# A change to a kernel

A Trainium2 kernel in raw Bass. Each change is traced through the code before it is run; then its result is given, and at the end why.

## The inputs

From the reference program:

~~~python
kernel_name = 'mk_vit_tower_d1_tok_img1024_r4_3a5fec'
~~~

The reference program's inputs, by name, type and shape:

~~~text
x: float32 [32, 3, 96, 96]
L0_tok_W_lin: float32 [256, 768]
L0_tok_b_lin: float32 [256]
L0_tok_class_token: float32 [1, 1, 256]
L0_tok_position_embeddings: float32 [1, 37, 256]
L0_attn_Wq: float32 [256, 256]
L0_attn_Wk: float32 [256, 256]
L0_attn_Wv: float32 [256, 256]
L0_attn_Wc: float32 [256, 256]
L0_ffn_w1: float32 [1024, 256]
L0_ffn_conv_w: float32 [1024, 1, 3]
L0_ffn_conv_b: float32 [1024]
L0_ffn_w2: float32 [256, 1024]
~~~

## The kernel

This version passes the check below. Parts that the changes do not touch are left out, as marked.

~~~python
import concourse.bass as bass
from concourse import mybir
from contextlib import ExitStack
def vit_tower(nc: bass.Bass, x, w_lin, b_lin, cls, pos, wq, wk, wv, wc, w1, conv_w, conv_b, w2, out):
    fp32 = mybir.dt.float32
    fp32r = mybir.dt.float32r
    bf16 = mybir.dt.bfloat16
    ALU = mybir.AluOpType
    ACT = mybir.ActivationFunctionType
    AX = mybir.AxisListType
    P = 128
    B, C, H, W = x.shape
    D, F = w_lin.shape
    HID = w1.shape[0]
    PS = 16
    HP, WP = H // PS, W // PS
    L = HP * WP + 1
    KF = F // P
    KD = D // P
    KH = HID // P
    HB = 16
    NHALF = B // HB
    GI = 8
    G = B // GI
    T = GI * L
    TI = P // L
    TILES = [(i * L, min(TI, GI - i) * L) for i in range(0, GI, TI)]
    NT = len(TILES)
    R = TI * L
    EPS_LN, EPS_K, EPS_Q = 1e-5, 1e-6, 1e-5
    ROUND = 1.5 * 2.0 ** 23
    QMAX = 127.0
    BANK = 512
    NPAIR = 4
    def step_uses(g):
        use = []
        if g < G:
            use += [("hnT", g), ("k", g)]
        if g >= 2:
            use += [("scale", g - 2)]
        if g < G:
            use += [("v", g), ("q", g)]
        if g == 0:
            use += [("x", 1, k) for k in range(KF)] + [("w1T",)]
        if 1 <= g <= G:
            use += [("xqT", g - 1)]
        if g + 1 < G:
            use += [("emb01", g + 1)]
        if g >= 2:
            use += [("f2_01", g - 2), ("f2_2", g - 2)]
        if 1 <= g <= G:
            use += [("f1", g - 1, 0), ("f1", g - 1, 1)]
        if g + 1 < G:
            use += [("emb2", g + 1)]
        if 1 <= g <= G:
            use += [("f1", g - 1, 2)]
        if g < G:
            use += [("wc01", g), ("wc2", g)]
        if g == 0:
            use += [("w2T",)]
        if 1 <= g <= G:
            use += [("f1", g - 1, 3)]
        return use
    ring = [("lin", 0), ("lin", 1)] + [("x", 0, k) for k in range(KF)] + [("emb01", 0), ("emb2", 0), ("wsum",)]
    ring += [u for g in range(G + 2) for u in step_uses(g)]
    pair_of = {key: n % NPAIR for n, key in enumerate(ring)}
    before = {key: ring[n - NPAIR] for n, key in enumerate(ring) if n >= NPAIR}
    with ExitStack() as ctx:
        def sb(name, shape, dt=fp32):
            return ctx.enter_context(nc.sbuf_tensor(name, shape, dt))
        def sem(name):
            return ctx.enter_context(nc.semaphore(name))
        x_sb = sb("x_sb", [HB * HP, C, PS * W])
        x_r = sb("x_r", [HB * HP, C, WP, PS * PS])
# ... lines 75 to 78 left out
        w2q = sb("w2q", [P, KD, HID], bf16)
        w1T = sb("w1T", [P, KD, KH, P], fp32r)
        w2T = sb("w2T", [P, KH, D], bf16)
        cw_sb = sb("cw_sb", [P, KH, 3])
# ... lines 83 to 87 left out
        ones = sb("ones", [P, P])
        image_start = sb("image_start", [P, KD * T])
        minus_half = sb("minus_half", [P, NT])
        wabs = sb("wabs", [P, 2])
        wmean = sb("wmean", [P, 2])
        wscale = sb("wscale", [P, 2])
        wstep = sb("wstep", [P, 2])
# ... lines 95 to 103 left out
        hnT = sb("hnT", [P, KD, T])
        k_sb = sb("k_sb", [P, KD, T])
        kv_sb = sb("kv_sb", [P, KD, T])
        ksum = sb("ksum", [P, KD, T])
        kvsum = sb("kvsum", [P, KD, T])
        krec = sb("krec", [P, KD, T])
# ... lines 110 to 114 left out
        var2 = sb("var2", [R, NT])
        rstd2 = sb("rstd2", [R, NT])
        cen = sb("cen", [R, NT, D])
        cmax = sb("cmax", [R, NT])
        amax1 = sb("amax1", [R, NT])
        step1 = sb("step1", [R, NT])
        inv1 = sb("inv1", [R, NT])
        fac1 = sb("fac1", [R, NT])
        qr = sb("qr", [R, NT, D])
        xq = sb("xq", [R, NT, D])
# ... lines 125 to 127 left out
        act_h = sb("act_h", [P, KH, T])
# ... lines 129 to 134 left out
        s_row = sb("s_row", [P, T])
        z = sb("z", [P, KH, T])
        w1_sb = z[:, :, :].rearrange("p k t -> p (k t)")[:, :KH * D]
        w2_sb = y[:, :, :].rearrange("p k t -> p (k t)")[:, :KD * HID]
        q2 = sb("q2", [P, KH, T], bf16)
        pairs = [ctx.enter_context(nc.psum_tensor(f"pair{i}", [P, 2, BANK], fp32)) for i in range(NPAIR)]
        def pair(key):
            return pairs[pair_of[key]]
        x_in = [[sem(f"x_in{h}_{c}") for c in range(C)] for h in range(NHALF)]
        lin_in, attn_w_in, wc_in, w1_in, w2_in, conv_in = (sem(n) for n in (
            "lin_in", "attn_w_in", "wc_in", "w1_in", "w2_in", "conv_in"))
# ... lines 146 to 150 left out
        w1r_d, w2r_d, w1q_ok, w2q_ok, w1T_ps, w1T_ok, w2T_ps, w2T_ok = (sem(n) for n in (
            "w1r_d", "w2r_d", "w1q_ok", "w2q_ok", "w1T_ps", "w1T_ok", "w2T_ps", "w2T_ok"))
        x_ps, emb_ps, hnT_ps, k_ps, v_ps, q_ps, wc_ps, xqT_ps, f1_ps, max_ps, row_ps, f2_ps = (sem(n) for n in (
            "x_ps", "emb_ps", "hnT_ps", "k_ps", "v_ps", "q_ps", "wc_ps", "xqT_ps", "f1_ps", "max_ps", "row_ps",
            "f2_ps"))
        patches_ok, xT_ok, h1_ok, st1_ok, mv1_ok, var1_ok, rstd1_ok, hn_ok, hnT_ok = (sem(n) for n in (
            "patches_ok", "xT_ok", "h1_ok", "st1_ok", "mv1_ok", "var1_ok", "rstd1_ok", "hn_ok", "hnT_ok"))
        k_ok, kv_ok, keps_ok, ksum_ok, kvsum_ok, krec_ok, mix_ok, tq_ok, o_ok = (sem(n) for n in (
            "k_ok", "kv_ok", "keps_ok", "ksum_ok", "kvsum_ok", "krec_ok", "mix_ok", "tq_ok", "o_ok"))
        h2_ok, st2_ok, mv2_ok, var2_ok, rstd2_ok, cen_ok, cmax_ok, am1_ok, amc1_ok, inv1_ok, fac1_ok = (
            sem(n) for n in ("h2_ok", "st2_ok", "mv2_ok", "var2_ok", "rstd2_ok", "cen_ok", "cmax_ok", "am1_ok",
                             "amc1_ok", "inv1_ok", "fac1_ok"))
        qr_ok, xq_ok, hi_ok, lo_ok = (sem(n) for n in ("qr_ok", "xq_ok", "hi_ok", "lo_ok"))
        tap1_ok, tap0_ok, conv_ok, silu_ok, hmax_ok, am2_ok, amc2_ok, inv2_ok, step2_ok, rep_ok, row_ok = (
            sem(n) for n in ("tap1_ok", "tap0_ok", "conv_ok", "silu_ok", "hmax_ok", "am2_ok", "amc2_ok", "inv2_ok",
                             "step2_ok", "rep_ok", "row_ok"))
        z_ok, q2_ok, out_ok, mv_init = sem("z_ok"), sem("q2_ok"), sem("out_ok"), sem("mv_init")
        def emptied(key):
            what, n = key[0], (key[1] if len(key) > 1 else 0)
            return {
                "lin": (lin_ok, n + 1), "x": (xT_ok, n * KF + key[-1] + 1 if what == "x" else 0),
# ... lines 172 to 175 left out
                "f1": (conv_ok, n * (KH // 2) + key[-1] + 1 if what == "f1" else 0), "scale": (row_ok, n + 1),
                "f2_01": (out_ok, n * NT + 2), "f2_2": (out_ok, n * NT + NT),
            }[what]
        x_v = x.rearrange("b c (hp p) w -> c b hp (p w)", p=PS)
        xT_v = xT[:, :, :].rearrange("p k (b l) -> p k b l", l=L)
        out_v = out.rearrange("b l d -> (b l) d")
        block = ctx.enter_context(nc.Block())
# ... lines 183 to 212 left out
        def _(pool):
# ... lines 214 to 218 left out
            pool.wait_ge(ident_ok, 1)
            nc.gpsimd.tensor_copy(ident_b[:, :], ident[:, :]).then_inc(identb_ok, 1)
            nc.gpsimd.memset(ones[:, :], 1.0).then_inc(ones_ok, 1)
            nc.gpsimd.memset(minus_half[:, :], -0.5).then_inc(small_ok, 1)
            nc.gpsimd.memset(image_start[:, :], 1.0).then_inc(start_z, 1)
            pool.wait_ge(start_z, 1)
            nc.gpsimd.memset(image_start[:, :].rearrange("p (i l) -> p i l", l=L)[:, :, 0], 0.0).then_inc(start_ok, 1)
# ... lines 226 to 229 left out
            def inv_root(var, rstd, var_ok, rstd_ok, g):
                pool.wait_ge(var_ok, g + 1)
                nc.gpsimd.tensor_tensor(rstd[:, :], var[:, :], minus_half[:R, :], ALU.pow).then_inc(rstd_ok, 1)
            def scale_hidden(f):
                pool.wait_ge(row_ok, f + 1)
                for i in range(KH // 2):
                    if f >= 1:
                        pool.wait_ge(q2_ok, 4 * (f - 1) + i + 1)
                    nc.gpsimd.tensor_tensor(z[:, 2 * i:2 * i + 2, :], act_h[:, 2 * i:2 * i + 2, :],
                                            s_row[:, :].unsqueeze(1).to_broadcast([P, 2, T]),
                                            ALU.mult).then_inc(z_ok, 1)
# ... lines 241 to 246 left out
                                        ALU.add).then_inc(r_d, 1)
                pool.wait_ge(r_d, 1)
                nc.gpsimd.tensor_scalar(w_sb[:, :], w_sb[:, :], -ROUND, 1.0, ALU.add, ALU.mult).then_inc(r_d, 1)
            for g in range(G + 2):
                if 1 <= g <= G:
                    inv_root(var2, rstd2, var2_ok, rstd2_ok, g - 1)
                if g >= 2:
                    scale_hidden(g - 2)
                if g + 1 < G:
                    inv_root(var1, rstd1, var1_ok, rstd1_ok, g + 1)
        @block.tensor
        def _(pe):
            def take(key):
                if key in before:
                    pe.wait_ge(*emptied(before[key]))
                return pair(key)
# ... lines 263 to 273 left out
            def transpose_x(half):
                for k in range(KF):
                    c, f0 = k // 2, (k % 2) * P
                    pe.wait_ge(patches_ok, half * C + c + 1)
                    ps = take(("x", half, k))
                    n = HB * HP
                    for wp in range(WP):
                        at = (wp % 3) * n
                        last = nc.tensor.transpose(ps[:, wp // 3, at:at + n], x_r[:, c, wp, f0:f0 + P], ident[:n, :n])
                    last.then_inc(x_ps, 1)
            def embed(g, j):
                t0, n = TILES[j]
                pe.wait_ge(xT_ok, KF * (g * GI // HB + 1))
                ps = take(("emb01" if j == 0 else "emb2", g)) if j != 1 else pair(("emb01", g))
                for k in range(KF):
                    last = nc.tensor.matmul(ps[:n, j % 2, :D], xT[:, k, g * T + t0:g * T + t0 + n], linT[:, k, :],
                                            start=(k == 0), stop=(k == KF - 1))
                last.then_inc(emb_ps, 1)
            def to_channels(g, key, src, src_ok, signal):
                ps = take((key, g))
                for j, (t0, n) in enumerate(TILES):
                    pe.wait_ge(src_ok, g * NT + j + 1)
                    for d in range(KD):
                        last = nc.tensor.transpose(ps[:, d, t0:t0 + n], src[:n, j, d * P:(d + 1) * P], ident[:n, :n])
                last.then_inc(signal, 1)
            def project(g, key, w_sb, signal):
                ps = take((key, g))
                pe.wait_ge(hnT_ok, g + 1)
                for e in range(KD):
                    for d in range(KD):
                        last = nc.tensor.matmul(ps[:, e, :T], w_sb[:, d, e * P:(e + 1) * P], hnT[:, d, :],
                                                start=(d == 0), stop=(d == KD - 1))
                last.then_inc(signal, 1)
# ... lines 307 to 315 left out
            def ffn_up(f, i):
                if i == 0:
                    pe.wait_ge(lo_ok, f + 1)
                    pe.wait_ge(w1T_ok, 1)
                ps = take(("f1", f, i))
                for b in range(2):
                    n = 0
                    for part in (xq_hi, xq_lo):
                        for d in range(KD):
                            last = nc.tensor.matmul(ps[:, b, :T], w1T[:, d, 2 * i + b, :], part[:, d, :],
                                                    start=(n == 0), stop=(n == 2 * KD - 1))
                            n += 1
                last.then_inc(f1_ps, 1)
# ... lines 329 to 340 left out
            def ffn_down(f):
                pe.wait_ge(q2_ok, KH // 2 * (f + 1))
                pe.wait_ge(w2T_ok, 1)
                for j, (t0, n) in enumerate(TILES):
                    if j != 1:
                        ps = take(("f2_01" if j == 0 else "f2_2", f))
                    for k in range(KH):
                        last = nc.tensor.matmul(ps[:n, j % 2, :D], q2[:, k, t0:t0 + n], w2T[:, k, :],
                                                start=(k == 0), stop=(k == KH - 1))
                    last.then_inc(f2_ps, 1)
# ... lines 351 to 355 left out
            def transpose_up_weights():
                pe.wait_ge(identb_ok, 1)
                pe.wait_ge(w1q_ok, 1)
                ps = take(("w1T",))[:, :, :].bitcast(bf16)
                for d in range(KD):
                    for k in range(KH):
                        last = nc.tensor.transpose(ps[:, d, k * P:(k + 1) * P], w1q[:, k, d * P:(d + 1) * P],
                                                   ident_b[:, :])
                last.then_inc(w1T_ps, 1)
            def transpose_down_weights():
                pe.wait_ge(w2q_ok, 1)
                ps = take(("w2T",))[:, :, :].bitcast(bf16)
                w2v = w2q[:, :, :].rearrange("p d (c k) -> p d k c", k=KH)
                for k in range(KH):
                    for d in range(KD):
                        at = (k % 4) * D + d * P
                        last = nc.tensor.transpose(ps[:, k // 4, at:at + P], w2v[:, d, k, :], ident_b[:, :])
                last.then_inc(w2T_ps, 1)
# ... lines 374 to 376 left out
            for j in range(NT):
                embed(0, j)
            weight_sum()
            for g in range(G + 2):
                f, e = g - 1, g - 2
                if g == 0:
                    pe.wait_ge(attn_w_in, 48)
                if g < G:
                    to_channels(g, "hnT", hn, hn_ok, hnT_ps)
                    project(g, "k", wk_sb, k_ps)
# ... lines 387 to 391 left out
                    ffn_row(e)
                if g < G:
                    project(g, "q", wq_sb, q_ps)
                if g == 0:
                    transpose_x(1)
                    transpose_up_weights()
                if 0 <= f < G:
                    to_channels(f, "xqT", xq, xq_ok, xqT_ps)
                if g + 1 < G:
                    embed(g + 1, 0)
                if e >= 0:
                    ffn_down(e)
                if 0 <= f < G:
                    ffn_up(f, 0)
                if g + 1 < G:
                    embed(g + 1, 1)
                if 0 <= f < G:
                    ffn_up(f, 1)
                if g + 1 < G:
                    embed(g + 1, 2)
                if 0 <= f < G:
                    ffn_up(f, 2)
                if g == 0:
                    pe.wait_ge(wc_in, 16)
                if g < G:
                    attn_out(g)
                if g == 0:
                    transpose_down_weights()
                if 0 <= f < G:
                    ffn_up(f, 3)
        @block.scalar
        def _(act):
# ... lines 424 to 430 left out
            def collect_x(half):
                for k in range(KF):
                    act.wait_ge(x_ps, half * KF + k + 1)
                    n = HB * HP
                    for b in range(2):
                        dst = xT_v[:, k, half * HB:(half + 1) * HB, 1:].rearrange("p b (hp wp) -> p wp b hp", wp=WP)
                        last = nc.scalar.copy(dst[:, 3 * b:3 * b + 3],
                                              pair(("x", half, k))[:, b, :3 * n].rearrange(
                                                  "p (w b h) -> p w b h", w=3, b=HB))
                    last.then_inc(xT_ok, 1)
# ... lines 441 to 450 left out
                if g >= 1:
                    act.wait_ge(o_ok, g)
                nc.scalar.activation(tq[:, :, :], pair(("q", g))[:, :, :T], ACT.Tanh, scale=0.5).then_inc(tq_ok, 1)
            def conv_middle(f, i):
                act.wait_ge(f1_ps, f * (KH // 2) + i + 1)
                if f >= 1:
                    act.wait_ge(silu_ok, (f - 1) * (KH // 2) + i + 1)
                for b in range(2):
                    k = 2 * i + b
                    nc.scalar.activation(y[:, k, :], pair(("f1", f, i))[:, b, :T], ACT.Identity, bias=cb_sb[:, k:k + 1],
                                         scale=cw_sb[:, k, 1:2]).then_inc(tap1_ok, 1)
            def silu(f, i):
                act.wait_ge(conv_ok, f * (KH // 2) + i + 1)
                if f >= 1:
                    act.wait_ge(z_ok, (f - 1) * (KH // 2) + i + 1)
                    act.wait_ge(hmax_ok, f)
                nc.scalar.activation(act_h[:, 2 * i:2 * i + 2, :], y[:, 2 * i:2 * i + 2, :],
                                     ACT.Silu).then_inc(silu_ok, 1)
# ... lines 469 to 481 left out
                nc.scalar.copy(xq_hi[:, :, :], pair(("xqT", g))[:, :, :T]).then_inc(hi_ok, 1)
            collect_x(0)
            weight_sums()
            for g in range(G + 2):
                f, e = g - 1, g - 2
                if g < G:
                    if g >= 1:
                        act.wait_ge(q_ps, g)
                    evacuate(("hnT", g), hnT_ps, g + 1, hnT[:, :, :], hnT_ok)
                    keys_exp(g)
                if e >= 0:
                    scale_row(e)
                if g < G:
                    query_tanh(g)
                if g == 0:
                    collect_x(1)
                    act.wait_ge(w1T_ps, 1)
                    nc.scalar.copy(w1T[:, :, :, :].rearrange("p d k c -> p d (k c)"),
                                   pair(("w1T",))[:, :, :].bitcast(bf16)).then_inc(w1T_ok, 1)
                    act.wait_ge(w2T_ps, 1)
                    nc.scalar.copy(w2T[:, :, :].rearrange("p (a b) d -> p a (b d)", a=2),
                                   pair(("w2T",))[:, :, :].bitcast(bf16)).then_inc(w2T_ok, 1)
                    act.wait_ge(conv_in, 32)
                if 0 <= f < G:
                    collect_hi(f)
                    for i in range(KH // 2):
                        conv_middle(f, i)
                    for i in range(KH // 2):
                        silu(f, i)
        @block.vector
        def _(dve):
            def regroup(half):
                for c in range(C):
                    dve.wait_ge(x_in[half][c], 16)
                    if half >= 1:
                        dve.wait_ge(x_ps, (half - 1) * KF + (c + 1) * KF // C)
                    nc.vector.tensor_copy(x_r[:, c, :, :].rearrange("r w (p q) -> r w p q", q=PS),
                                          x_sb[:, c, :].rearrange("r (p w q) -> r w p q", p=PS, q=PS)).then_inc(
                                              patches_ok, 1)
            def embed_add(g, j):
                    t0, n = TILES[j]
                    if g >= 2:
                        dve.wait_ge(h2_ok, (g - 1) * NT)
                    dve.wait_ge(emb_ps, g * NT + j + 1)
                    ps = pair(("emb01" if j < 2 else "emb2", g))
                    nc.vector.tensor_tensor(h1[:n, g % 2, j, :], ps[:n, j % 2, :D], pos_sb[:n, :], ALU.add).then_inc(h1_ok, 1)
# ... lines 528 to 547 left out
                first = k_sb[:, :, :].rearrange("p d (i l) -> p d i l", l=L)[:, :, :, 0]
                dve.wait_ge(kv_ok, g + 1)
                nc.vector.tensor_scalar(first, first, EPS_K, None, ALU.add).then_inc(keps_ok, 1)
            def running_mean(g):
                dve.wait_ge(start_ok, 1)
                dve.wait_ge(keps_ok, g + 1)
                nc.vector.tensor_tensor_scan(ksum[:, :, :].rearrange("p d t -> p (d t)"), image_start[:, :],
                                             k_sb[:, :, :].rearrange("p d t -> p (d t)"), 0.0, ALU.mult,
                                             ALU.add).then_inc(ksum_ok, 1)
                nc.vector.tensor_tensor_scan(kvsum[:, :, :].rearrange("p d t -> p (d t)"), image_start[:, :],
                                             kv_sb[:, :, :].rearrange("p d t -> p (d t)"), 0.0, ALU.mult,
                                             ALU.add).then_inc(kvsum_ok, 1)
                dve.wait_ge(ksum_ok, g + 1)
                nc.vector.reciprocal(krec[:, :, :], ksum[:, :, :]).then_inc(krec_ok, 1)
                dve.wait_ge(krec_ok, g + 1)
                dve.wait_ge(kvsum_ok, g + 1)
                nc.vector.tensor_tensor(mix[:, :, :], kvsum[:, :, :], krec[:, :, :], ALU.mult).then_inc(mix_ok, 1)
                dve.wait_ge(mix_ok, g + 1)
                dve.wait_ge(tq_ok, g + 1)
                if g >= 1:
                    dve.wait_ge(wc_ps, g * NT)
                nc.vector.scalar_tensor_tensor(o_t[:, :, :].rearrange("p d t -> p (d t)"),
                                               tq[:, :, :].rearrange("p d t -> p (d t)"), 1.0,
                                               mix[:, :, :].rearrange("p d t -> p (d t)"), ALU.add,
                                               ALU.mult).then_inc(o_ok, 1)
# ... lines 573 to 578 left out
                    nc.vector.scalar_tensor_tensor(h2[:n, g % 2, j, :], ps[:n, j % 2, :D], 0.5, h1[:n, g % 2, j, :], ALU.mult,
                                                   ALU.add).then_inc(h2_ok, 1)
            def token_scales(g):
                for j, (t0, n) in enumerate(TILES):
                    nc.vector.tensor_scalar(cen[:n, j, :], h2[:n, g % 2, j, :], mv2[:n, j, 0:1], None,
                                            ALU.subtract).then_inc(cen_ok, 1)
                for j, (t0, n) in enumerate(TILES):
                    dve.wait_ge(cen_ok, g * NT + j + 1)
                    nc.vector.tensor_reduce(cmax[:n, j:j + 1], cen[:n, j, :], AX.X, ALU.max,
                                            apply_absolute_value=True).then_inc(cmax_ok, 1)
                dve.wait_ge(rstd2_ok, g + 1)
                dve.wait_ge(cmax_ok, g * NT + NT)
                nc.vector.tensor_tensor(amax1[:, :], cmax[:, :], rstd2[:, :], ALU.mult).then_inc(am1_ok, 1)
                dve.wait_ge(am1_ok, g + 1)
                nc.vector.tensor_scalar(step1[:, :], amax1[:, :], EPS_Q, 1.0 / QMAX, ALU.max, ALU.mult).then_inc(amc1_ok, 1)
                dve.wait_ge(amc1_ok, g + 1)
                nc.vector.reciprocal(inv1[:, :], step1[:, :]).then_inc(inv1_ok, 1)
                dve.wait_ge(inv1_ok, g + 1)
                nc.vector.tensor_tensor(fac1[:, :], inv1[:, :], rstd2[:, :], ALU.mult)
                nc.vector.tensor_scalar(step1[:, :], step1[:, :], wmean[:R, 0:1], None, ALU.mult).then_inc(fac1_ok, 1)
            def quantise_tokens(g):
                dve.wait_ge(fac1_ok, g + 1)
                if g >= 1:
                    dve.wait_ge(xqT_ps, g)
                for j, (t0, n) in enumerate(TILES):
                    nc.vector.tensor_scalar(qr[:n, j, :], cen[:n, j, :], fac1[:n, j:j + 1], ROUND, ALU.mult,
                                            ALU.add).then_inc(qr_ok, 1)
                for j, (t0, n) in enumerate(TILES):
                    dve.wait_ge(qr_ok, g * NT + j + 1)
                    nc.vector.tensor_scalar(xq[:n, j, :], qr[:n, j, :], ROUND, step1[:n, j:j + 1], ALU.subtract,
                                            ALU.mult).then_inc(xq_ok, 1)
            def collect_lo(g):
                dve.wait_ge(hi_ok, g + 1)
                nc.vector.tensor_tensor(xq_lo[:, :, :], pair(("xqT", g))[:, :, :T], xq_hi[:, :, :].bitcast(fp32),
                                        ALU.subtract).then_inc(lo_ok, 1)
            def conv_sides(f, i):
                ps = pair(("f1", f, i))
                yv = y[:, :, :].rearrange("p k (i l) -> p k i l", l=L)
                for b in range(2):
                    k, v = 2 * i + b, ps[:, b, :T].rearrange("p (i l) -> p i l", l=L)
                    dve.wait_ge(tap1_ok, f * KH + k + 1)
                    nc.vector.scalar_tensor_tensor(yv[:, k, :, 1:], v[:, :, :L - 1], cw_sb[:, k, 0:1], yv[:, k, :, 1:],
                                                   ALU.mult, ALU.add).then_inc(tap0_ok, 1)
                for b in range(2):
                    k, v = 2 * i + b, ps[:, b, :T].rearrange("p (i l) -> p i l", l=L)
                    dve.wait_ge(tap0_ok, f * KH + k + 1)
                    last = nc.vector.scalar_tensor_tensor(yv[:, k, :, :L - 1], v[:, :, 1:], cw_sb[:, k, 2:3],
                                                          yv[:, k, :, :L - 1], ALU.mult, ALU.add)
                last.then_inc(conv_ok, 1)
            def hidden_max(f):
                dve.wait_ge(silu_ok, (f + 1) * (KH // 2))
                if f >= 1:
                    dve.wait_ge(max_ps, f)
                nc.vector.tensor_reduce(hmax[:, :], act_h[:, :, :].rearrange("p k t -> p t k"), AX.X, ALU.max,
                                        apply_absolute_value=True).then_inc(hmax_ok, 1)
# ... lines 634 to 644 left out
                dve.wait_ge(inv2_ok, f + 1)
                nc.vector.tensor_copy(s_rep[:, :, :], inv2[:, :].unsqueeze(2).to_broadcast([R, NT, P])).then_inc(rep_ok, 1)
            def quantise_hidden(f):
                for i in range(KH // 2):
                    dve.wait_ge(z_ok, f * (KH // 2) + i + 1)
                    if f >= 1:
                        dve.wait_ge(f2_ps, f * NT)
                    nc.vector.tensor_scalar(q2[:, 2 * i:2 * i + 2, :], z[:, 2 * i:2 * i + 2, :], ROUND, ROUND, ALU.add,
                                            ALU.subtract).then_inc(q2_ok, 1)
            def finish(f):
                dve.wait_ge(step2_ok, f + 1)
                for j, (t0, n) in enumerate(TILES):
                    dve.wait_ge(f2_ps, f * NT + j + 1)
                    if f >= 2:
                        dve.wait_ge(stored[f % 2], 16 * NT * (f // 2))
                    ps = pair(("f2_01" if j < 2 else "f2_2", f))
                    nc.vector.scalar_tensor_tensor(o_sb[:n, f % 2, j, :], ps[:n, j % 2, :D], step2[:n, j:j + 1],
                                                   h2[:n, f % 2, j, :], ALU.mult, ALU.add).then_inc(out_ok, 1)
# ... lines 663 to 667 left out
            def first_moments(g):
                moments(g, h1, h1_ok, stats, mv, var1, st1_ok, mv1_ok, var1_ok)
            def second_moments(g):
                moments(g, h2, h2_ok, stats2, mv2, var2, st2_ok, mv2_ok, var2_ok)
            def clip_weights(w_sb, wqq, r_d, ok):
                dve.wait_ge(r_d, 2)
                nc.vector.tensor_scalar(wqq[:, :, :].rearrange("p a b -> p (a b)"), w_sb[:, :], 1.0, -1.0, ALU.min,
                                        ALU.max).then_inc(ok, 1)
# ... lines 676 to 681 left out
            nc.vector.tensor_scalar(wmean[:, :], pair(("wsum",))[:, 0, 0:2], 1.0 / (HID * D), 1e-5, ALU.mult,
                                    ALU.max).then_inc(wmean_d, 1)
            dve.wait_ge(wmean_d, 1)
            nc.vector.reciprocal(wscale[:, :], wmean[:, :]).then_inc(wscale_ok, 1)
            for g in range(G + 2):
                f, e = g - 1, g - 2
                if e >= 0:
                    hidden_max(e)
                if 0 <= f < G:
                    second_moments(f)
                if e >= 0:
                    hidden_scales(e)
                if 0 <= f < G:
                    token_scales(f)
                    quantise_tokens(f)
                if g < G:
                    key_values(g)
                if e >= 0:
                    quantise_hidden(e)
                if g == 0:
                    regroup(1)
                    clip_weights(w1_sb, w1q, w1r_d, w1q_ok)
                if 0 <= f < G:
                    collect_lo(f)
                if g < G:
                    running_mean(g)
                if g == 0:
                    clip_weights(w2_sb, w2q, w2r_d, w2q_ok)
                if 0 <= f < G:
                    conv_sides(f, 0)
                if e >= 0:
                    finish(e)
                if g + 1 < G:
                    embed_add(g + 1, 0)
                    embed_add(g + 1, 1)
                if 0 <= f < G:
                    conv_sides(f, 1)
                if g + 1 < G:
                    embed_add(g + 1, 2)
# ... lines 721 to 723 left out
                    residual(g)
                if 0 <= f < G:
                    conv_sides(f, 3)
                if g + 1 < G:
                    first_moments(g + 1)
                    normalise(g + 1)
_INS = ['x', 'L0_tok_W_lin', 'L0_tok_b_lin', 'L0_tok_class_token', 'L0_tok_position_embeddings', 'L0_attn_Wq',
        'L0_attn_Wk', 'L0_attn_Wv', 'L0_attn_Wc', 'L0_ffn_w1', 'L0_ffn_conv_w', 'L0_ffn_conv_b', 'L0_ffn_w2']
_OUTS = [((32, 37, 256), 'float32')]
def kernel(**inputs):
# ... lines 734 to 739 left out
    for name in _INS:
        a = _np.ascontiguousarray(inputs[name])
        arrays[f"in_{name}_dram"] = a
        args.append(nc.dram_tensor(f"in_{name}_dram", a.shape, _mybir.dt.from_np(a.dtype), kind="ExternalInput").ap())
    for i, (shape, dtype) in enumerate(_OUTS):
        dt = _mybir.dt.from_np(_np.dtype(dtype))
        args.append(nc.dram_tensor(f"out_{i}_dram", shape, dt, kind="ExternalOutput").ap())
# ... lines 747 to 751 left out
~~~

## The check

Each version is built for the chip and then run in the instruction-level simulator with its race detector on. The run must end, and the outputs must be finite and agree with the reference within bounds. A version can fail by a data race, a semaphore race, a deadlock, NaN or inf, wrong values, a read of memory that it has not written, or a refusal by the build. The simulator fills memory that was never written with NaN and refuses most reads of bytes that still belong to an earlier tile.

## Change 1, to the kernel above

~~~diff
--- before.py
+++ after.py
@@ -32,36 +32,18 @@
     QMAX = 127.0
     BANK = 512
     NPAIR = 4
+    BY_POOL = (1, 3)
     def step_uses(g):
-        use = []
-        if g < G:
-            use += [("hnT", g), ("k", g)]
-        if g >= 2:
-            use += [("scale", g - 2)]
-        if g < G:
-            use += [("v", g), ("q", g)]
-        if g == 0:
-            use += [("x", 1, k) for k in range(KF)] + [("w1T",)]
-        if 1 <= g <= G:
-            use += [("xqT", g - 1)]
-        if g + 1 < G:
-            use += [("emb01", g + 1)]
-        if g >= 2:
-            use += [("f2_01", g - 2), ("f2_2", g - 2)]
-        if 1 <= g <= G:
-            use += [("f1", g - 1, 0), ("f1", g - 1, 1)]
-        if g + 1 < G:
-            use += [("emb2", g + 1)]
-        if 1 <= g <= G:
-            use += [("f1", g - 1, 2)]
-        if g < G:
-            use += [("wc01", g), ("wc2", g)]
-        if g == 0:
-            use += [("w2T",)]
-        if 1 <= g <= G:
-            use += [("f1", g - 1, 3)]
+        f, e = g - 1, g - 2
+        att, up, down, nxt = g < G, 0 <= f < G, e >= 0, g + 1 < G
+        f2 = [("f2_01", e), ("f2_2", e)] * down
+        use = [("hnT", g), ("k", g)] * att + [("scale", e)] * down + [("v", g), ("q", g)] * att
+        use += ([("x", 1, k) for k in range(KF)] + [("w2T",)]) * (g == 1)
+        use += [("xqT", f)] * up + [("emb01", g + 1)] * (nxt and g > 0) + f2 * att
+        use += [("f1", f, 0), ("f1", f, 1)] * up + f2 * (not att) + [("emb2", g + 1)] * nxt
+        use += [("f1", f, 2)] * up + [("wc01", g), ("wc2", g)] * att + [("w1T",)] * (g == 0) + [("f1", f, 3)] * up
         return use
-    ring = [("lin", 0), ("lin", 1)] + [("x", 0, k) for k in range(KF)] + [("emb01", 0), ("emb2", 0), ("wsum",)]
+    ring = [("lin", 0), ("lin", 1)] + [("x", 0, k) for k in range(KF)] + [("emb01", 0), ("emb2", 0), ("wsum",), ("emb01", 1)]
     ring += [u for g in range(G + 2) for u in step_uses(g)]
     pair_of = {key: n % NPAIR for n, key in enumerate(ring)}
     before = {key: ring[n - NPAIR] for n, key in enumerate(ring) if n >= NPAIR}
@@ -88,6 +70,7 @@
         ones = sb("ones", [P, P])
         image_start = sb("image_start", [P, KD * T])
         minus_half = sb("minus_half", [P, NT])
+        round_sb = sb("round_sb", [P, 1])
         wabs = sb("wabs", [P, 2])
         wmean = sb("wmean", [P, 2])
         wscale = sb("wscale", [P, 2])
@@ -165,6 +148,7 @@
             sem(n) for n in ("tap1_ok", "tap0_ok", "conv_ok", "silu_ok", "hmax_ok", "am2_ok", "amc2_ok", "inv2_ok",
                              "step2_ok", "rep_ok", "row_ok"))
         z_ok, q2_ok, out_ok, mv_init = sem("z_ok"), sem("q2_ok"), sem("out_ok"), sem("mv_init")
+        tap2_ok, tap2_added, zv_ok, regrouped = sem("tap2_ok"), sem("tap2_added"), sem("zv_ok"), sem("regrouped")
         def emptied(key):
             what, n = key[0], (key[1] if len(key) > 1 else 0)
             return {
@@ -176,6 +160,8 @@
                 "f1": (conv_ok, n * (KH // 2) + key[-1] + 1 if what == "f1" else 0), "scale": (row_ok, n + 1),
                 "f2_01": (out_ok, n * NT + 2), "f2_2": (out_ok, n * NT + NT),
             }[what]
+        def by_dve(f):
+            return KH // 4 if f == G - 1 else 0
         x_v = x.rearrange("b c (hp p) w -> c b hp (p w)", p=PS)
         xT_v = xT[:, :, :].rearrange("p k (b l) -> p k b l", l=L)
         out_v = out.rearrange("b l d -> (b l) d")
@@ -219,6 +205,7 @@
             pool.wait_ge(ident_ok, 1)
             nc.gpsimd.tensor_copy(ident_b[:, :], ident[:, :]).then_inc(identb_ok, 1)
             nc.gpsimd.memset(ones[:, :], 1.0).then_inc(ones_ok, 1)
+            nc.gpsimd.memset(round_sb[:, :], ROUND)
             nc.gpsimd.memset(minus_half[:, :], -0.5).then_inc(small_ok, 1)
             nc.gpsimd.memset(image_start[:, :], 1.0).then_inc(start_z, 1)
             pool.wait_ge(start_z, 1)
@@ -230,11 +217,31 @@
             def inv_root(var, rstd, var_ok, rstd_ok, g):
                 pool.wait_ge(var_ok, g + 1)
                 nc.gpsimd.tensor_tensor(rstd[:, :], var[:, :], minus_half[:R, :], ALU.pow).then_inc(rstd_ok, 1)
+            def regroup(half):
+                for c in range(C):
+                    pool.wait_ge(x_in[half][c], 16)
+                    pool.wait_ge(x_ps, (half - 1) * KF + (c + 1) * KF // C)
+                    nc.gpsimd.tensor_scalar(x_r[:, c, :, :].rearrange("r w (p q) -> r w p q", q=PS),
+                                            x_sb[:, c, :].rearrange("r (p w q) -> r w p q", p=PS, q=PS), 1.0, 1.0,
+                                            ALU.mult, ALU.mult).then_inc(regrouped, 1)
+            def round_tokens(g):
+                if g >= 1:
+                    pool.wait_ge(xqT_ps, g)
+                pool.wait_ge(fac1_ok, g + 1)
+                for j, (t0, n) in enumerate(TILES):
+                    pool.wait_ge(qr_ok, g * NT + j + 1)
+                    nc.gpsimd.tensor_scalar(xq[:n, j, :], qr[:n, j, :], -ROUND, step1[:n, j:j + 1], ALU.add,
+                                            ALU.mult).then_inc(xq_ok, 1)
+            def add_last_tap(f, i):
+                pool.wait_ge(conv_ok, f * (KH // 2) + i + 1)
+                yv, uv = (t[:, 2 * i:2 * i + 2, :].rearrange("p k (i l) -> p k i l", l=L)[:, :, :, :L - 1]
+                          for t in (y, act_h))
+                nc.gpsimd.tensor_tensor(yv, yv, uv, ALU.add).then_inc(tap2_added, 1)
             def scale_hidden(f):
                 pool.wait_ge(row_ok, f + 1)
-                for i in range(KH // 2):
+                for i in range(by_dve(f), KH // 2):
                     if f >= 1:
-                        pool.wait_ge(q2_ok, 4 * (f - 1) + i + 1)
+                        pool.wait_ge(q2_ok, KH // 2 * (f - 1) + i + 1)
                     nc.gpsimd.tensor_tensor(z[:, 2 * i:2 * i + 2, :], act_h[:, 2 * i:2 * i + 2, :],
                                             s_row[:, :].unsqueeze(1).to_broadcast([P, 2, T]),
                                             ALU.mult).then_inc(z_ok, 1)
@@ -247,13 +254,20 @@
                                         ALU.add).then_inc(r_d, 1)
                 pool.wait_ge(r_d, 1)
                 nc.gpsimd.tensor_scalar(w_sb[:, :], w_sb[:, :], -ROUND, 1.0, ALU.add, ALU.mult).then_inc(r_d, 1)
+            regroup(1)
             for g in range(G + 2):
-                if 1 <= g <= G:
-                    inv_root(var2, rstd2, var2_ok, rstd2_ok, g - 1)
-                if g >= 2:
-                    scale_hidden(g - 2)
+                f, e = g - 1, g - 2
+                if 0 <= f < G:
+                    round_tokens(f)
+                if e >= 0:
+                    scale_hidden(e)
+                if 0 <= f < G:
+                    for i in BY_POOL:
+                        add_last_tap(f, i)
                 if g + 1 < G:
                     inv_root(var1, rstd1, var1_ok, rstd1_ok, g + 1)
+                if g < G:
+                    inv_root(var2, rstd2, var2_ok, rstd2_ok, g)
         @block.tensor
         def _(pe):
             def take(key):
@@ -274,7 +288,7 @@
             def transpose_x(half):
                 for k in range(KF):
                     c, f0 = k // 2, (k % 2) * P
-                    pe.wait_ge(patches_ok, half * C + c + 1)
+                    pe.wait_ge(regrouped if half else patches_ok, c + 1)
                     ps = take(("x", half, k))
                     n = HB * HP
                     for wp in range(WP):
@@ -377,10 +391,11 @@
             for j in range(NT):
                 embed(0, j)
             weight_sum()
+            embed(1, 0)
+            embed(1, 1)
+            pe.wait_ge(attn_w_in, 48)
             for g in range(G + 2):
                 f, e = g - 1, g - 2
-                if g == 0:
-                    pe.wait_ge(attn_w_in, 48)
                 if g < G:
                     to_channels(g, "hnT", hn, hn_ok, hnT_ps)
                     project(g, "k", wk_sb, k_ps)
@@ -392,21 +407,21 @@
                     ffn_row(e)
                 if g < G:
                     project(g, "q", wq_sb, q_ps)
-                if g == 0:
+                if g == 1:
                     transpose_x(1)
-                    transpose_up_weights()
+                    transpose_down_weights()
                 if 0 <= f < G:
                     to_channels(f, "xqT", xq, xq_ok, xqT_ps)
-                if g + 1 < G:
+                if 0 < g < G - 1:
                     embed(g + 1, 0)
-                if e >= 0:
+                    embed(g + 1, 1)
+                if e >= 0 and g < G:
                     ffn_down(e)
                 if 0 <= f < G:
                     ffn_up(f, 0)
-                if g + 1 < G:
-                    embed(g + 1, 1)
-                if 0 <= f < G:
                     ffn_up(f, 1)
+                if e >= 0 and g >= G:
+                    ffn_down(e)
                 if g + 1 < G:
                     embed(g + 1, 2)
                 if 0 <= f < G:
@@ -416,7 +431,7 @@
                 if g < G:
                     attn_out(g)
                 if g == 0:
-                    transpose_down_weights()
+                    transpose_up_weights()
                 if 0 <= f < G:
                     ffn_up(f, 3)
         @block.scalar
@@ -451,6 +466,13 @@
                 if g >= 1:
                     act.wait_ge(o_ok, g)
                 nc.scalar.activation(tq[:, :, :], pair(("q", g))[:, :, :T], ACT.Tanh, scale=0.5).then_inc(tq_ok, 1)
+            def scale_tokens(g):
+                act.wait_ge(fac1_ok, g + 1)
+                if g >= 1:
+                    act.wait_ge(xq_ok, g * NT)
+                for j, (t0, n) in enumerate(TILES):
+                    nc.scalar.activation(qr[:n, j, :], cen[:n, j, :], ACT.Identity, bias=round_sb[:n, :],
+                                         scale=fac1[:n, j:j + 1]).then_inc(qr_ok, 1)
             def conv_middle(f, i):
                 act.wait_ge(f1_ps, f * (KH // 2) + i + 1)
                 if f >= 1:
@@ -459,8 +481,19 @@
                     k = 2 * i + b
                     nc.scalar.activation(y[:, k, :], pair(("f1", f, i))[:, b, :T], ACT.Identity, bias=cb_sb[:, k:k + 1],
                                          scale=cw_sb[:, k, 1:2]).then_inc(tap1_ok, 1)
+                if i in BY_POOL:
+                    if f >= 1:
+                        act.wait_ge(z_ok, f * (KH // 2))
+                        act.wait_ge(hmax_ok, f)
+                    for b in range(2):
+                        k = 2 * i + b
+                        src = pair(("f1", f, i))[:, b, :T].rearrange("p (i l) -> p i l", l=L)[:, :, 1:]
+                        dst = act_h[:, k, :].rearrange("p (i l) -> p i l", l=L)[:, :, :L - 1]
+                        nc.scalar.activation(dst, src, ACT.Copy, scale=cw_sb[:, k, 2:3]).then_inc(tap2_ok, 1)
             def silu(f, i):
                 act.wait_ge(conv_ok, f * (KH // 2) + i + 1)
+                if i in BY_POOL:
+                    act.wait_ge(tap2_added, f * len(BY_POOL) + BY_POOL.index(i) + 1)
                 if f >= 1:
                     act.wait_ge(z_ok, (f - 1) * (KH // 2) + i + 1)
                     act.wait_ge(hmax_ok, f)
@@ -482,6 +515,7 @@
                 nc.scalar.copy(xq_hi[:, :, :], pair(("xqT", g))[:, :, :T]).then_inc(hi_ok, 1)
             collect_x(0)
             weight_sums()
+            act.wait_ge(conv_in, 32)
             for g in range(G + 2):
                 f, e = g - 1, g - 2
                 if g < G:
@@ -489,32 +523,36 @@
                         act.wait_ge(q_ps, g)
                     evacuate(("hnT", g), hnT_ps, g + 1, hnT[:, :, :], hnT_ok)
                     keys_exp(g)
+                if 0 <= f < G:
+                    scale_tokens(f)
                 if e >= 0:
                     scale_row(e)
                 if g < G:
                     query_tanh(g)
                 if g == 0:
-                    collect_x(1)
                     act.wait_ge(w1T_ps, 1)
                     nc.scalar.copy(w1T[:, :, :, :].rearrange("p d k c -> p d (k c)"),
                                    pair(("w1T",))[:, :, :].bitcast(bf16)).then_inc(w1T_ok, 1)
+                if g == 1:
+                    collect_x(1)
                     act.wait_ge(w2T_ps, 1)
                     nc.scalar.copy(w2T[:, :, :].rearrange("p (a b) d -> p a (b d)", a=2),
                                    pair(("w2T",))[:, :, :].bitcast(bf16)).then_inc(w2T_ok, 1)
-                    act.wait_ge(conv_in, 32)
                 if 0 <= f < G:
                     collect_hi(f)
                     for i in range(KH // 2):
                         conv_middle(f, i)
-                    for i in range(KH // 2):
+                        if f == G - 1 and i >= 1:
+                            silu(f, i - 1)
+                    for i in range(KH // 2 if f < G - 1 else 0):
                         silu(f, i)
+                    if f == G - 1:
+                        silu(f, KH // 2 - 1)
         @block.vector
         def _(dve):
             def regroup(half):
                 for c in range(C):
                     dve.wait_ge(x_in[half][c], 16)
-                    if half >= 1:
-                        dve.wait_ge(x_ps, (half - 1) * KF + (c + 1) * KF // C)
                     nc.vector.tensor_copy(x_r[:, c, :, :].rearrange("r w (p q) -> r w p q", q=PS),
                                           x_sb[:, c, :].rearrange("r (p w q) -> r w p q", p=PS, q=PS)).then_inc(
                                               patches_ok, 1)
@@ -548,7 +586,7 @@
                 first = k_sb[:, :, :].rearrange("p d (i l) -> p d i l", l=L)[:, :, :, 0]
                 dve.wait_ge(kv_ok, g + 1)
                 nc.vector.tensor_scalar(first, first, EPS_K, None, ALU.add).then_inc(keps_ok, 1)
-            def running_mean(g):
+            def running_sums(g):
                 dve.wait_ge(start_ok, 1)
                 dve.wait_ge(keps_ok, g + 1)
                 nc.vector.tensor_tensor_scan(ksum[:, :, :].rearrange("p d t -> p (d t)"), image_start[:, :],
@@ -557,9 +595,13 @@
                 nc.vector.tensor_tensor_scan(kvsum[:, :, :].rearrange("p d t -> p (d t)"), image_start[:, :],
                                              kv_sb[:, :, :].rearrange("p d t -> p (d t)"), 0.0, ALU.mult,
                                              ALU.add).then_inc(kvsum_ok, 1)
+            def running_mean(g, between):
                 dve.wait_ge(ksum_ok, g + 1)
-                nc.vector.reciprocal(krec[:, :, :], ksum[:, :, :]).then_inc(krec_ok, 1)
-                dve.wait_ge(krec_ok, g + 1)
+                for d in range(KD):
+                    nc.vector.reciprocal(krec[:, d, :], ksum[:, d, :]).then_inc(krec_ok, 1)
+                    if d == 0:
+                        between()
+                dve.wait_ge(krec_ok, KD * (g + 1))
                 dve.wait_ge(kvsum_ok, g + 1)
                 nc.vector.tensor_tensor(mix[:, :, :], kvsum[:, :, :], krec[:, :, :], ALU.mult).then_inc(mix_ok, 1)
                 dve.wait_ge(mix_ok, g + 1)
@@ -579,6 +621,8 @@
                     nc.vector.scalar_tensor_tensor(h2[:n, g % 2, j, :], ps[:n, j % 2, :D], 0.5, h1[:n, g % 2, j, :], ALU.mult,
                                                    ALU.add).then_inc(h2_ok, 1)
             def token_scales(g):
+                if g >= 1:
+                    dve.wait_ge(qr_ok, g * NT)
                 for j, (t0, n) in enumerate(TILES):
                     nc.vector.tensor_scalar(cen[:n, j, :], h2[:n, g % 2, j, :], mv2[:n, j, 0:1], None,
                                             ALU.subtract).then_inc(cen_ok, 1)
@@ -588,6 +632,8 @@
                                             apply_absolute_value=True).then_inc(cmax_ok, 1)
                 dve.wait_ge(rstd2_ok, g + 1)
                 dve.wait_ge(cmax_ok, g * NT + NT)
+                if g >= 1:
+                    dve.wait_ge(xq_ok, g * NT)
                 nc.vector.tensor_tensor(amax1[:, :], cmax[:, :], rstd2[:, :], ALU.mult).then_inc(am1_ok, 1)
                 dve.wait_ge(am1_ok, g + 1)
                 nc.vector.tensor_scalar(step1[:, :], amax1[:, :], EPS_Q, 1.0 / QMAX, ALU.max, ALU.mult).then_inc(amc1_ok, 1)
@@ -596,17 +642,6 @@
                 dve.wait_ge(inv1_ok, g + 1)
                 nc.vector.tensor_tensor(fac1[:, :], inv1[:, :], rstd2[:, :], ALU.mult)
                 nc.vector.tensor_scalar(step1[:, :], step1[:, :], wmean[:R, 0:1], None, ALU.mult).then_inc(fac1_ok, 1)
-            def quantise_tokens(g):
-                dve.wait_ge(fac1_ok, g + 1)
-                if g >= 1:
-                    dve.wait_ge(xqT_ps, g)
-                for j, (t0, n) in enumerate(TILES):
-                    nc.vector.tensor_scalar(qr[:n, j, :], cen[:n, j, :], fac1[:n, j:j + 1], ROUND, ALU.mult,
-                                            ALU.add).then_inc(qr_ok, 1)
-                for j, (t0, n) in enumerate(TILES):
-                    dve.wait_ge(qr_ok, g * NT + j + 1)
-                    nc.vector.tensor_scalar(xq[:n, j, :], qr[:n, j, :], ROUND, step1[:n, j:j + 1], ALU.subtract,
-                                            ALU.mult).then_inc(xq_ok, 1)
             def collect_lo(g):
                 dve.wait_ge(hi_ok, g + 1)
                 nc.vector.tensor_tensor(xq_lo[:, :, :], pair(("xqT", g))[:, :, :T], xq_hi[:, :, :].bitcast(fp32),
@@ -614,16 +649,22 @@
             def conv_sides(f, i):
                 ps = pair(("f1", f, i))
                 yv = y[:, :, :].rearrange("p k (i l) -> p k i l", l=L)
+                if i in BY_POOL:
+                    dve.wait_ge(tap2_ok, 2 * (f * len(BY_POOL) + BY_POOL.index(i) + 1))
                 for b in range(2):
                     k, v = 2 * i + b, ps[:, b, :T].rearrange("p (i l) -> p i l", l=L)
                     dve.wait_ge(tap1_ok, f * KH + k + 1)
-                    nc.vector.scalar_tensor_tensor(yv[:, k, :, 1:], v[:, :, :L - 1], cw_sb[:, k, 0:1], yv[:, k, :, 1:],
-                                                   ALU.mult, ALU.add).then_inc(tap0_ok, 1)
-                for b in range(2):
-                    k, v = 2 * i + b, ps[:, b, :T].rearrange("p (i l) -> p i l", l=L)
-                    dve.wait_ge(tap0_ok, f * KH + k + 1)
-                    last = nc.vector.scalar_tensor_tensor(yv[:, k, :, :L - 1], v[:, :, 1:], cw_sb[:, k, 2:3],
-                                                          yv[:, k, :, :L - 1], ALU.mult, ALU.add)
+                    last = nc.vector.scalar_tensor_tensor(yv[:, k, :, 1:], v[:, :, :L - 1], cw_sb[:, k, 0:1],
+                                                          yv[:, k, :, 1:], ALU.mult, ALU.add)
+                    if i not in BY_POOL:
+                        last.then_inc(tap0_ok, 1)
+                if i not in BY_POOL:
+                    done = f * (KH - 2 * len(BY_POOL)) + 2 * sum(m not in BY_POOL for m in range(i))
+                    for b in range(2):
+                        k, v = 2 * i + b, ps[:, b, :T].rearrange("p (i l) -> p i l", l=L)
+                        dve.wait_ge(tap0_ok, done + b + 1)
+                        last = nc.vector.scalar_tensor_tensor(yv[:, k, :, :L - 1], v[:, :, 1:], cw_sb[:, k, 2:3],
+                                                              yv[:, k, :, :L - 1], ALU.mult, ALU.add)
                 last.then_inc(conv_ok, 1)
             def hidden_max(f):
                 dve.wait_ge(silu_ok, (f + 1) * (KH // 2))
@@ -645,8 +686,16 @@
                 dve.wait_ge(inv2_ok, f + 1)
                 nc.vector.tensor_copy(s_rep[:, :, :], inv2[:, :].unsqueeze(2).to_broadcast([R, NT, P])).then_inc(rep_ok, 1)
             def quantise_hidden(f):
+                for i in range(by_dve(f)):
+                    dve.wait_ge(row_ok, f + 1)
+                    nc.vector.tensor_tensor(z[:, 2 * i:2 * i + 2, :], act_h[:, 2 * i:2 * i + 2, :],
+                                            s_row[:, :].unsqueeze(1).to_broadcast([P, 2, T]),
+                                            ALU.mult).then_inc(zv_ok, 1)
                 for i in range(KH // 2):
-                    dve.wait_ge(z_ok, f * (KH // 2) + i + 1)
+                    if i < by_dve(f):
+                        dve.wait_ge(zv_ok, i + 1)
+                    else:
+                        dve.wait_ge(z_ok, f * (KH // 2) + i + 1 - by_dve(f))
                     if f >= 1:
                         dve.wait_ge(f2_ps, f * NT)
                     nc.vector.tensor_scalar(q2[:, 2 * i:2 * i + 2, :], z[:, 2 * i:2 * i + 2, :], ROUND, ROUND, ALU.add,
@@ -683,38 +732,38 @@
                                     ALU.max).then_inc(wmean_d, 1)
             dve.wait_ge(wmean_d, 1)
             nc.vector.reciprocal(wscale[:, :], wmean[:, :]).then_inc(wscale_ok, 1)
+            embed_add(1, 0)
+            embed_add(1, 1)
             for g in range(G + 2):
                 f, e = g - 1, g - 2
                 if e >= 0:
                     hidden_max(e)
                 if 0 <= f < G:
-                    second_moments(f)
+                    token_scales(f)
                 if e >= 0:
                     hidden_scales(e)
-                if 0 <= f < G:
-                    token_scales(f)
-                    quantise_tokens(f)
                 if g < G:
                     key_values(g)
+                    running_sums(g)
+                if 0 <= f < G:
+                    collect_lo(f)
+                if f == G - 1:
+                    conv_sides(f, 0)
+                    conv_sides(f, 1)
                 if e >= 0:
                     quantise_hidden(e)
+                if g < G:
+                    def between():
+                        if 0 < g < G - 1:
+                            embed_add(g + 1, 0)
+                            embed_add(g + 1, 1)
+                    running_mean(g, between)
                 if g == 0:
-                    regroup(1)
                     clip_weights(w1_sb, w1q, w1r_d, w1q_ok)
-                if 0 <= f < G:
-                    collect_lo(f)
-                if g < G:
-                    running_mean(g)
-                if g == 0:
-                    clip_weights(w2_sb, w2q, w2r_d, w2q_ok)
-                if 0 <= f < G:
+                if g < G and e >= 0:
+                    finish(e)
+                if 0 <= f < G - 1:
                     conv_sides(f, 0)
-                if e >= 0:
-                    finish(e)
-                if g + 1 < G:
-                    embed_add(g + 1, 0)
-                    embed_add(g + 1, 1)
-                if 0 <= f < G:
                     conv_sides(f, 1)
                 if g + 1 < G:
                     embed_add(g + 1, 2)
@@ -724,9 +773,16 @@
                     residual(g)
                 if 0 <= f < G:
                     conv_sides(f, 3)
+                if g >= G:
+                    finish(e)
                 if g + 1 < G:
                     first_moments(g + 1)
+                if g < G:
+                    second_moments(g)
+                if g + 1 < G:
                     normalise(g + 1)
+                if g == 0:
+                    clip_weights(w2_sb, w2q, w2r_d, w2q_ok)
 _INS = ['x', 'L0_tok_W_lin', 'L0_tok_b_lin', 'L0_tok_class_token', 'L0_tok_position_embeddings', 'L0_attn_Wq',
         'L0_attn_Wk', 'L0_attn_Wv', 'L0_attn_Wc', 'L0_ffn_w1', 'L0_ffn_conv_w', 'L0_ffn_conv_b', 'L0_ffn_w2']
 _OUTS = [((32, 37, 256), 'float32')]
~~~

### Trace

1. The diff in order.
- `step_uses` and `ring`: pair order changes; `("emb01", 1)` moves to the prologue, x half 1 and `w2T` to g=1, `w1T` to the end of g=0.
- New `round_sb`; new semaphores `tap2_ok`, `tap2_added`, `zv_ok`, `regrouped`; `by_dve`.
- Pool: gains `regroup(1)`, `round_tokens` (`xq`), `add_last_tap` (`y`); `scale_hidden` starts at `by_dve(f)`; `inv_root` on `var2` comes one step earlier.
- PE: new order of embeds, `ffn_down` and weight transposes.
- ACT: `scale_tokens` writes `qr`; tap 2 goes into `act_h`; silu interleaved for the last group; the `conv_in` wait moves up.
- DVE: `quantise_tokens` gone, `running_mean` split, `conv_sides` thinned, `z` partly on DVE, `second_moments` moved.

2. Constants: G=4, L=37, T=296, NT=3, R=111, KF=6, KD=2, KH=8 (the old literal 4 is KH//2). `by_dve` is 2 for f=3, else 0.

3. Does ring order equal PE order? g=0: hnT0, k0, v0, q0, emb2 1, wc01, wc2, w1T; PE calls `embed(1, 2)`, `attn_out`, `transpose_up_weights`. g=1: x(1,0..5), w2T, xqT0, emb01 2, f1 0/1, emb2 2, f1 2, wc, f1 3; PE matches. g=2 and 3 put f2 before f1 0; g=4 puts it after f1 1, as the two `ffn_down` branches do. Lines inside the v/scale part are left out, but that part of the order is unchanged.

4. Can a pair wait deadlock? q0 waits for emb01 1, emptied by `embed_add(1, 0/1)`, which DVE now issues before its loop. At g=1, emb01 2 reuses x(1,4)'s pair, freed by ACT's `collect_x(1)`; ACT reaches it after `scale_tokens(0)`, which needs `fac1_ok`=1 from DVE's first work of the step. f1(0,2) needs emb01 2 emptied; DVE does that in `between`, before `conv_sides(0, 0)`. At g=2, f1(1,1) needs emb01 3, also added in `between`; emb2 3 needs f2_01 0, emptied by `finish(0)` ahead of the convs. At g=4, f1(3,2) needs f1(3,0), i.e. `conv_ok` 13, and `conv_sides(3, 0)` precedes `quantise_hidden(2)`. No cycle appears; the `emptied` entries for some keys are left out.

5. `regroup(1)` on Pool: it waits `x_ps` 2, 4, 6 before overwriting `x_r` chunk c, so half 0's transposes of that chunk are done. PE waits `regrouped` 1, 2, 3. `patches_ok` stays at 3 for half 0. `load_x` is left out. Operands are SBUF only, legal for Pool.

6. `round_sb`: its memset carries no increment, and ACT reads it in another engine. Is it ordered? The memset precedes `inv_root(var2, ..., 0)` on Pool; each Q7 core takes its share of instructions in turn, and `rstd2_ok` completes only when all cores finish, as the Trainium skill's GPSIMD page states. DVE's `token_scales` waits `rstd2_ok`, then increments `fac1_ok`, on which ACT waits. The chain closes it.

7. Token quantisation across three engines. ACT writes `qr` after `fac1_ok` ≥ g+1 and, from g=1, `xq_ok` ≥ 3g, so Pool's earlier reads are over. Pool waits `qr_ok` per tile, `xqT_ps` before reusing `xq`, and `fac1_ok` for `step1`. DVE reuses `cen` and `fac1` behind `qr_ok` ≥ 3g, and `step1` behind `xq_ok` ≥ 3g. `fac1`'s write has no increment of its own, but the next DVE instruction increments `fac1_ok`, in the engine's FIFO order. The single fused rounding on ScalarE can flip a tie, no more.

8. Early `second_moments(g)`: it follows `residual(g)`, and `token_scales(g-1)`, the previous reader of `mv2` and `rstd2`, came earlier in the step. Pool's `inv_root(var2, g)` runs after `inv_root(var1, g+1)`; DVE issues first then second moments and waits `rstd1_ok` only afterwards. No cycle.

9. Tap 2 through `act_h`. For f=1, ACT waits `z_ok` ≥ 4 and `hmax_ok` ≥ 1: all of group 0's reads by Pool and by the max are over. For f=3 it waits 12, and groups 0 to 2 give 4 each, so the smaller count of the last group does not enter. Pool supplies it in the same step before `add_last_tap`, from `row_ok`, which ACT issued earlier. `ffn_max` is left out, but it is not the printed reader of `act_h`.

10. Bank conflict between ACT's tap 2 and DVE's tap 0? Both read the same bank. `dve.wait_ge(tap2_ok, 2 * (f * len(BY_POOL) + BY_POOL.index(i) + 1))` gives 2 for (0,1), 4 for (0,3), 16 for (3,3); two increments per call agree. DVE reads only after both ACT reads, so `conv_ok` also covers ACT when the pair is reused.

11. `tap0_ok`: i=0 gives `done`=4f, i=2 gives 4f+2; increments are two each, 16 at the end. Pool adds after `conv_ok`; silu waits `tap2_added` 2f+1 and 2f+2. Silu then overwrites the tap-2 bytes only after Pool's read. The last-group ACT order is conv 0, conv 1, silu 0, conv 2, silu 1, conv 3, silu 2, silu 3; silu 1 needs `conv_ok` 14, reached before `quantise_hidden(2)`. It progresses.

12. Last `z`: DVE writes blocks 0 and 1 after `row_ok` 4 and waits `zv_ok` 1, 2; Pool writes 2 and 3, giving `z_ok` 13 and 14, matching `12 + i + 1 - 2`. Pool's `q2_ok` waits 11 and 12 cover the reuse of its blocks.

13. `krec_ok` gives two per group and the wait is 2(g+1). `h2` parity: `finish(e)` shares a slot with `residual(g)`; for g<4 finish is issued first. `y` holds `w2_sb` until the clip at the end of g=0; `conv_middle(0, 0)` follows `f1_ps`, which PE issues after waiting `w2q_ok`. `z` as `w1_sb` is likewise over before step 2.

14. Operand check: `ACT.Copy` takes an AP scale and PSUM input with SBUF output; the Trainium skill's ScalarE pages allow per-partition scale operands and mention special operand handling for Copy only in passing. The effect of that builder path is not printed.

15. No printed line gives a fault. The riskiest new access is ACT's tap 2 write into `act_h`, closed by `act.wait_ge(z_ok, f * (KH // 2))` together with `hmax_ok`; the tap-2 bank read is closed by the `tap2_ok` wait. The forecast is that the version passes, with the left-out helpers as the remaining risk.

Verdict before the run: it passes the check (chance of passing: 83 in 100).

### Result

The version passed the check.

## Why change 1 passed

A near version deadlocked:

~~~text
DeadlockException: Deadlock detected!
simulate(): machine quiescent with 21 timeline(s) still parked — deadlock:
  core 0 I-1002: parked on SemWait { wait: SyncWait { sync_type: semaphore, id: 145, ant_name: Some("q_ps"), wait_mode: sem_ge_imm, wait_value: Some(1), wait_reg: None }, receive_overhead_ns: 8 }
  core 0 I-1304: parked on SemWait { wait: SyncWait { sync_type: semaphore, id: 168, ant_name: Some("tq_ok"), wait_mode: sem_ge_imm, wait_value: Some(1), wait_reg: None }, receive_overhead_ns: 7 }
[cut]
~~~

From that version to this one:

~~~diff
--- before.py
+++ after.py
@@ -393,4 +393,5 @@
             weight_sum()
             embed(1, 0)
+            embed(1, 1)
             pe.wait_ge(attn_w_in, 48)
             for g in range(G + 2):
@@ -412,7 +413,6 @@
                 if 0 <= f < G:
                     to_channels(f, "xqT", xq, xq_ok, xqT_ps)
-                if g + 1 < G:
-                    if g > 0:
-                        embed(g + 1, 0)
+                if 0 < g < G - 1:
+                    embed(g + 1, 0)
                     embed(g + 1, 1)
                 if e >= 0 and g < G:
@@ -733,4 +733,6 @@
             dve.wait_ge(wmean_d, 1)
             nc.vector.reciprocal(wscale[:, :], wmean[:, :]).then_inc(wscale_ok, 1)
+            embed_add(1, 0)
+            embed_add(1, 1)
             for g in range(G + 2):
                 f, e = g - 1, g - 2
@@ -759,6 +761,4 @@
                 if g == 0:
                     clip_weights(w1_sb, w1q, w1r_d, w1q_ok)
-                    embed_add(1, 0)
-                    embed_add(1, 1)
                 if g < G and e >= 0:
                     finish(e)
~~~

The tightest place is the pair of `("q", 0)`. The ring puts `("emb01", 1)` exactly four entries earlier, so with `NPAIR = 4` both use one PSUM pair. `project(0, "q", ...)` begins with `take`, which waits until that pair is emptied. The `emb01` entry of `emptied` is left out; the emptying work is `embed_add(1, 0)` and `embed_add(1, 1)`.

In this version PE issues `embed(1, 0)` and `embed(1, 1)` before its loop, and DVE issues both `embed_add` calls before its own. Nothing in the group-0 attention chain has to finish first.

The near version issued `embed(1, 1)` after `project(0, "q", ...)` on PE, and both adds after `running_mean(0, ...)` on DVE. That closes a cycle: q0 waits for the adds, ACT's tanh waits for q0, `running_mean` waits `tq_ok`, and the adds stand behind it. PE alone also blocks itself, since `embed(1, 1)` stands behind q0.

The message fits: I-1002 is parked on `q_ps` ≥ 1 (likely ACT's tanh) and I-1304 on `tq_ok` ≥ 1 (likely `running_mean(0, ...)`). The 21 parked timelines are cut, so PE's own wait is not shown. The deciding rule comes from the code: each engine runs its stream in order, and a wait cannot be met by work queued behind it.

The trace in hindsight. The forecast was right. Step 4 decided it: "q0 waits for emb01 1, emptied by `embed_add(1, 0/1)`, which DVE now issues before its loop." It closes the DVE half of the cycle. It does not name the PE half, `embed(1, 1)` ahead of the loop.



The recounted pair distances, `tap2_ok` 2, 4, 16, `conv_ok` 13 and 14, and `z_ok` 13 and 14 all hold. Step 4 rests on the left-out `emptied` entries, step 8 on `moments` and `normalise`, step 14 on an unprinted builder path; the pass settles these for the build and the simulator only. In step 7, `fac1` reaching ACT through the next DVE instruction's increment assumes completion order, not run on a chip.

To carry over. When a buffer ring is reordered so that a pair is claimed earlier, find the entry `NPAIR` later and check, on every engine, that the work which fills and empties the pair stands before any wait that depends on that later entry.
